# Splitting the token tile into two float32r parts on GpSimd in `attend`: a staging buffer and its semaphores

A Trainium2 kernel in raw Bass, reviewed for correctness before it was run.

## The reference

~~~python
import numpy as np
import jax
import jax.numpy as jnp
def _softmax(x, axis=-1):
    return jax.nn.softmax(x, axis=axis)
def _gelu(x):
    return jax.nn.gelu(x, approximate=True)
def _silu(x):
    return jax.nn.silu(x)
def _sigmoid(x):
    return jax.nn.sigmoid(x)
def _layernorm(x, axis=-1, eps=1e-05):
    m = jnp.mean(x, axis=axis, keepdims=True)
    v = jnp.var(x, axis=axis, keepdims=True)
    return (x - m) / jnp.sqrt(v + eps)
def _scatter_add(tgt, idx, src, axis=0):
    return tgt.at[idx].add(src)
def _segment_sum(src, seg, n):
    return jax.ops.segment_sum(src, seg, n)
kernel_name = 'mk_seq_preln_d1_jaxref_r4_4c3b13'
def setup_inputs(seed: int=0):
    np.random.seed(seed)
    _w = jnp.asarray
    def _L0_attn_setup():
        import jax, jax.numpy as jnp
        import numpy as np
        B, L, D = (8, 1024, 256)
        EPS = 1e-05
        key = jax.random.key(seed)
        ks = jax.random.split(key, 8)
        s = 0.02
        return {'x': jax.random.normal(ks[0], (B, L, D), dtype=jnp.float32), 'decay': jnp.full((D,), 0.9, dtype=jnp.float32), 'Wr': jax.random.normal(ks[1], (D, D), dtype=jnp.float32) * s, 'br': jnp.zeros((D,), dtype=jnp.float32), 'Wg': jax.random.normal(ks[2], (D, D), dtype=jnp.float32) * s, 'bg': jnp.zeros((D,), dtype=jnp.float32), 'Wo': jax.random.normal(ks[3], (D, D), dtype=jnp.float32) * s, 'bo': jnp.zeros((D,), dtype=jnp.float32), 'ln_w': jnp.ones((D,), dtype=jnp.float32), 'ln_b': jnp.zeros((D,), dtype=jnp.float32)}
    _L0_attn_in = _L0_attn_setup()
    def _L0_ffn_setup():
        import jax, jax.numpy as jnp
        import numpy as np
        NUM_HEADS = 16
        TOP_K = 2
        key = jax.random.key(seed)
        ks = jax.random.split(key, 5)
        B, S, D, E = (4, 512, 256, 8)
        scale = 0.02
        return {'x': jax.random.normal(ks[0], (B, S, D), dtype=jnp.float32), 'W_qkv': jax.random.normal(ks[1], (D, 3 * D), dtype=jnp.float32) * scale, 'b_qkv': jnp.zeros((3 * D,), dtype=jnp.float32), 'W_gate': jax.random.normal(ks[2], (D, E), dtype=jnp.float32) * scale, 'b_gate': jnp.zeros((E,), dtype=jnp.float32), 'W_experts': jax.random.normal(ks[3], (E, D, D), dtype=jnp.float32) * scale, 'b_experts': jnp.zeros((E, D), dtype=jnp.float32)}
    _L0_ffn_in = _L0_ffn_setup()
    _d = {'L0_attn_x': _L0_attn_in['x'], 'L0_attn_decay': _L0_attn_in['decay'], 'L0_attn_Wr': _L0_attn_in['Wr'], 'L0_attn_br': _L0_attn_in['br'], 'L0_attn_Wg': _L0_attn_in['Wg'], 'L0_attn_bg': _L0_attn_in['bg'], 'L0_attn_Wo': _L0_attn_in['Wo'], 'L0_attn_bo': _L0_attn_in['bo'], 'L0_attn_ln_w': _L0_attn_in['ln_w'], 'L0_attn_ln_b': _L0_attn_in['ln_b'], 'L0_ffn_W_qkv': _L0_ffn_in['W_qkv'], 'L0_ffn_b_qkv': _L0_ffn_in['b_qkv'], 'L0_ffn_W_gate': _L0_ffn_in['W_gate'], 'L0_ffn_b_gate': _L0_ffn_in['b_gate'], 'L0_ffn_W_experts': _L0_ffn_in['W_experts'], 'L0_ffn_b_experts': _L0_ffn_in['b_experts']}
    _x0 = _d['L0_attn_x']
    _d['L0_attn_x'] = jax.random.normal(jax.random.fold_in(jax.random.key(seed), 1), (4, 2048, 256), dtype=_x0.dtype)
    del _x0
    return _d
def reference(L0_attn_x, L0_attn_decay, L0_attn_Wr, L0_attn_br, L0_attn_Wg, L0_attn_bg, L0_attn_Wo, L0_attn_bo, L0_attn_ln_w, L0_attn_ln_b, L0_ffn_W_qkv, L0_ffn_b_qkv, L0_ffn_W_gate, L0_ffn_b_gate, L0_ffn_W_experts, L0_ffn_b_experts):
    def _L0_attn_ref(x, decay, Wr, br, Wg, bg, Wo, bo, ln_w, ln_b):
        import jax, jax.numpy as jnp
        import numpy as np
        B, L, D = (8, 1024, 256)
        EPS = 1e-05
        b, l, d = x.shape
        decay_factor = jax.nn.sigmoid(decay)
        one_minus = 1.0 - decay_factor
        z = jax.nn.sigmoid(jnp.einsum('bld,ed->ble', x, Wg) + bg)
        x_t_first = jnp.moveaxis(x, 1, 0)
        z_t_first = jnp.moveaxis(z, 1, 0)
        def step(h, inp):
            x_t, z_t = inp
            pred_x = h @ Wr.T + br
            error = x_t - pred_x
            h_new = decay_factor * h + one_minus * (z_t * error)
            return (h_new, h_new)
        h0 = jnp.zeros((b, d), dtype=x.dtype)
        _, ys = jax.lax.scan(step, h0, (x_t_first, z_t_first))
        y = jnp.moveaxis(ys, 0, 1)
        mean = jnp.mean(y, axis=-1, keepdims=True)
        var = jnp.mean(jnp.square(y - mean), axis=-1, keepdims=True)
        y = (y - mean) * jax.lax.rsqrt(var + EPS) * ln_w + ln_b
        return jnp.einsum('bld,ed->ble', y, Wo) + bo
    def _L0_ffn_ref(x, W_qkv, b_qkv, W_gate, b_gate, W_experts, b_experts):
        import jax, jax.numpy as jnp
        import numpy as np
        NUM_HEADS = 16
        TOP_K = 2
        B, S, D = x.shape
        H = NUM_HEADS
        hd = D // H
        E = W_gate.shape[-1]
        qkv = (x @ W_qkv + b_qkv).reshape(B, S, 3, H, hd)
        q, k, v = (qkv[:, :, 0], qkv[:, :, 1], qkv[:, :, 2])
        attn = jnp.einsum('bqhd,bkhd->bhqk', q, k) / jnp.sqrt(jnp.asarray(hd, x.dtype))
        attn = jax.nn.softmax(attn, axis=-1)
        attn_out = jnp.einsum('bhqk,bkhd->bqhd', attn, v).reshape(B, S, D)
        gate = jax.nn.softmax(x @ W_gate + b_gate, axis=-1)
        top_g, top_i = jax.lax.top_k(gate, TOP_K)
        combine = jnp.sum(jax.nn.one_hot(top_i, E, dtype=x.dtype) * top_g[..., None], axis=2)
        expert_out = jnp.einsum('bsd,edf->bsef', x, W_experts) + b_experts
        moe_out = jnp.einsum('bsef,bse->bsf', expert_out, combine)
        return attn_out + moe_out
    x = L0_attn_x
    x = x + _L0_attn_ref(_layernorm(x, axis=-1), L0_attn_decay, L0_attn_Wr, L0_attn_br, L0_attn_Wg, L0_attn_bg, L0_attn_Wo, L0_attn_bo, L0_attn_ln_w, L0_attn_ln_b)
    x = x + _L0_ffn_ref(_layernorm(x, axis=-1), L0_ffn_W_qkv, L0_ffn_b_qkv, L0_ffn_W_gate, L0_ffn_b_gate, L0_ffn_W_experts, L0_ffn_b_experts)
    return x
_drawn_inputs = setup_inputs
def setup_inputs(seed=0):
    import zlib
    import numpy as np
    out = dict(_drawn_inputs(seed))
    spreads = {'L0_attn_decay': (0.8999999761581421, 0.2),
     'L0_attn_br': (0.0, 0.1),
     'L0_attn_bg': (0.0, 0.447),
     'L0_attn_bo': (0.0, 0.1),
     'L0_attn_ln_w': (1.0, 0.2),
     'L0_attn_ln_b': (0.0, 0.1),
     'L0_ffn_b_qkv': (0.0, 0.1),
     'L0_ffn_b_gate': (0.0, 0.1),
     'L0_ffn_b_experts': (0.0, 0.349)}
    factors = {}
    for name, (base, spread) in spreads.items():
        noise = np.random.default_rng([zlib.crc32(name.encode()), seed]).standard_normal(out[name].shape)
        drawn = base * np.exp(spread * noise) if base else spread * noise
        out[name] = jnp.asarray(drawn.astype(out[name].dtype))
    for name, factor in factors.items():
        out[name] = (out[name] * factor).astype(out[name].dtype)
    return out
~~~

## The kernel before

This version passed the check below.

Parts that the change does not touch are left out, as marked.

~~~python
from contextlib import ExitStack, nullcontext
import concourse.bass as bass
from concourse import mybir
F32 = mybir.dt.float32
F32R = mybir.dt.float32r
BF16 = mybir.dt.bfloat16
I32 = mybir.dt.int32
ALU = mybir.AluOpType
ACT = mybir.ActivationFunctionType
AX = mybir.AxisListType
P = 128
B, L, D = 4, 2048, 256
DH = D // P
T = B * L
TILES = T // P
EPS = 1e-5
SPAN = 512
SPANS = T // SPAN
STEPS = 32
CHUNKS = L // STEPS
LANES = B * CHUNKS
GL = LANES // 2
GB = B // 2
SWEEPS = 4
TOLERANCE = 2.0 ** -21
HEADS, HD = 16, 16
E, TOP_K = 8, 2
V_DECAY, V_BR, V_BG, V_LNW, V_LNB, V_BQ, V_BK = range(0, 14, 2)
NVEC = 14
# ... lines 30 to 38 left out
def statistics(nc, vec, own, s, sums, spread, n):
# ... lines 40 to 42 left out
    own.add(nc.vector.tensor_tensor(s["a"][:, 0:n], me, mo, ALU.add))
    own.add(nc.vector.tensor_tensor(s["b"][:, 0:n], me, mo, ALU.subtract))
    own.add(nc.vector.tensor_tensor(s["c"][:, 0:n], qe, qo, ALU.add))
    own.wait(vec)
# ... lines 47 to 71 left out
def normalise_and_gate(nc, k):
    X, gain, drive, vec_in = k["xy"], k["gain"], k["drive"], k["vec"]
    with ExitStack() as ctx:
        sem = lambda name: ctx.enter_context(nc.semaphore(name))
        sb = lambda name, shape, dt=F32: ctx.enter_context(nc.sbuf_tensor(name, shape, dt))
        ps = lambda name, shape, dt=F32: ctx.enter_context(nc.psum_tensor(name, shape, dt))
        PARTS = 8
        PT = TILES // PARTS
# ... lines 80 to 101 left out
        def _(vec):
# ... lines 103 to 113 left out
            def normalised(g, u):
                for j in range(4):
                    ins = nc.vector.tensor_scalar(xn[:, u, j, :], X[:, bass.ds(g * 4 + j, 1), :].rearrange("p o d -> p (o d)"),
                                                  s["mean"][:, bass.ds(g * 4 + j, 1)],
                                                  s["rstd"][:, bass.ds(g * 4 + j, 1)], ALU.subtract, ALU.mult)
                ins.then_inc(xn_ready, 1)
            def second_half(g, u):
                vec.wait_ge(xnT_psum, g + 1)
                nc.vector.tensor_copy(drive[:, 1, bass.ds(g * SPAN, SPAN)], xnT_ps[:, u, 1, :]).then_inc(xnT_ready, 1)
            def gain_and_drive(mine, g):
# ... lines 124 to 128 left out
                for m in range(DH):
                    mine.add(nc.vector.scalar_tensor_tensor(
                        out=drive[:, m, bass.ds(g * SPAN, SPAN)], in0=drive[:, m, bass.ds(g * SPAN, SPAN)],
                        scalar=vec_in[:, V_BR + m:V_BR + m + 1], in1=gain[:, m, bass.ds(g * SPAN, SPAN)],
                        op0=ALU.subtract, op1=ALU.mult))
            def body(g, u, is_first, is_last, ends):
                if not is_last:
                    second_half(g + 1, 1 - u)
                if not ends:
                    normalised(g + 2, u)
                if not is_first:
                    gain_and_drive(Steps(drive_own, g * 4 - 4), g - 1)
            for u in range(2):
# ... lines 142 to 146 left out
        def _(act):
# ... lines 148 to 152 left out
            def first_half(g, u):
                act.wait_ge(xnT_psum, g + 1)
                nc.scalar.activation(drive[:, 0, bass.ds(g * SPAN, SPAN)], xnT_ps[:, u, 0, :], ACT.Identity).then_inc(xnT_act, 1)
            def body(g, u, is_first, is_last, ends):
                if not is_last:
                    first_half(g + 1, 1 - u)
                for m in range(DH):
# ... lines 160 to 165 left out
        def _(pe):
            def turn(g, u):
# ... lines 168 to 172 left out
                ins.then_inc(xnT_psum, 1)
            def body(g, u, is_first, is_last, ends):
                if not is_last:
                    turn(g + 1, 1 - u)
                pe.wait_ge(xnT_ready, g + 1)
# ... lines 178 to 193 left out
def sweep(nc, k, name, count, when=always, first=0):
# ... lines 195 to 197 left out
    gain = k["gain"][:].rearrange("p m (c s) -> p m c s", s=STEPS)
    at_step = lambda a, g, t: a[:, :, g * GL:(g + 1) * GL, bass.ds(t + first, 1)].rearrange("p m c o -> p m (c o)")
    S = STEPS - first
    with ExitStack() as ctx:
        sem = lambda n: ctx.enter_context(nc.semaphore(f"{name}_{n}"))
        sb = lambda n, shape, dt=F32: ctx.enter_context(nc.sbuf_tensor(f"{name}_{n}", shape, dt))
        ps = lambda n, shape, dt=F32: ctx.enter_context(nc.psum_tensor(f"{name}_{n}", shape, dt))
# ... lines 205 to 215 left out
        TURN = 2
        @block.vector
        def _(vec):
            with when(vec), vec.Fori(0, count) as n:
# ... lines 220 to 227 left out
                with vec.Fori(0, S) as t:
                    turn = Steps(own, n * (4 + TURN * S) + 4 + t * TURN)
                    for g in range(2):
# ... lines 231 to 236 left out
                        nc.vector.tensor_tensor(state[:, g, :, :], free[:, g, :, :], bent[:, g, :, :],
                                                ALU.subtract).then_inc(state_ready[g], 1)
                for g in range(2):
                    vec.wait_ge(state_ready[g], (n + 1) * (S + 1))
# ... lines 241 to 253 left out
        def _(act):
# ... lines 255 to 260 left out
            with when(act), act.Fori(0, count) as n:
# ... lines 262 to 264 left out
                with act.Fori(0, S) as t:
                    for g in range(2):
                        act.wait_ge(state_ready[g], n * (S + 1) + t + 2)
                        keep_state(g)
                        nc.scalar.copy(at_step(hist, g, t), state[:, g, :, :]).then_inc(stored[g], 1)
        @block.gpsimd
        def _(pool):
            with when(pool), pool.Fori(0, count) as n:
                with pool.Fori(0, S) as t:
                    for g in range(2):
                        for m in range(DH):
                            pool.wait_ge(kept_ready[g], (n * (S + 1) + t) * DH + m + 1)
                            ins = nc.gpsimd.tensor_tensor(free[:, g, m, :], kept[:, g, m, :], at_step(drive, g, t)[:, m, :], ALU.add)
                        ins.then_inc(free_ready[g], 1)
def prepare_sweeps(nc, k):
    with ExitStack() as ctx:
        wr_in = ctx.enter_context(nc.semaphore("wr_in"))
# ... lines 282 to 291 left out
def look_at_defect(nc, k):
    with ExitStack() as ctx:
        sem = lambda n: ctx.enter_context(nc.semaphore(f"defect_{n}"))
        sb = lambda n, shape, dt=F32: ctx.enter_context(nc.sbuf_tensor(f"defect_{n}", shape, dt))
        size, gap, wide = sb("size", [P, 2, DH, GL]), sb("gap", [P, 2, DH, GL]), sb("wide", [P, 2, DH, GL])
        most, bound, close, all_close = sb("most", [P, DH]), sb("bound", [P, DH]), sb("close", [P, 2, DH, GL]), sb("all_close", [P, 1])
        total = ctx.enter_context(nc.psum_tensor("defect_total", [P, 1], F32))
# ... lines 299 to 301 left out
        def _(vec):
# ... lines 303 to 308 left out
            for g in range(2):
                for m in range(DH):
                    mine.add(nc.vector.tensor_tensor(lanes_of(gap, g)[:, m, :, 1:CHUNKS],
                                                     lanes_of(k["state"], g)[:, m, :, 0:CHUNKS - 1],
                                                     lanes_of(k["start"], g)[:, m, :, 1:CHUNKS], ALU.subtract))
            mine.add(nc.vector.tensor_reduce(most[:], size[:].rearrange("p g m c -> p m g c"), AX.XY, ALU.max))
            mine.wait(vec)
# ... lines 316 to 329 left out
def project_states(nc, k):
    hist = k["xy"][:].rearrange("p t d -> p (t d)").rearrange("p (m t) -> p m t", m=DH)
    vec_in = k["vec"]
    SLOTS = 4
    with ExitStack() as ctx:
        sem = lambda n: ctx.enter_context(nc.semaphore(f"proj_{n}"))
        sb = lambda n, shape, dt=F32: ctx.enter_context(nc.sbuf_tensor(f"proj_{n}", shape, dt))
        ps = lambda n, shape, dt=F32: ctx.enter_context(nc.psum_tensor(f"proj_{n}", shape, dt))
# ... lines 338 to 361 left out
        def _(sp):
# ... lines 363 to 378 left out
            for u in range(SLOTS):
                sp.wait_ge(x1_out[u], 16 * SPANS // SLOTS)
        @block.gpsimd
        def _(pool):
            pool.wait_ge(added_ready, 1)
            with pool.Fori(0, SPANS // SLOTS) as i:
                for u in range(SLOTS):
                    pool.wait_ge(x_in[u], i * 16 + 16)
                    nc.gpsimd.tensor_tensor(x1[:, u, :, :], x1[:, u, :, :], added[:].unsqueeze(1).to_broadcast([P, 4, D]),
                                            ALU.add).then_inc(xb_ready, 1)
        @block.scalar
# ... lines 390 to 432 left out
        def _(vec):
# ... lines 434 to 452 left out
            for q in range(DH):
                nc.vector.tensor_tensor(centred[:, q, :], scaled[:, q, :], o_ps[:, 0, 0, :], ALU.subtract)
            nc.vector.tensor_tensor(added[:], o_ps[:, 1, 0, :], bo[:], ALU.add).then_inc(added_ready, 1)
            vec.wait_ge(root_ready, 1)
# ... lines 457 to 478 left out
def run_block(nc, sems, build_block):
    with nc.Block() as block:
        build_block(block)
    for s in sems:
        nc.gpsimd.sem_clear(s)
    nc.all_engine_barrier()
SAFE = 160.0
Q_PARTS = (0, 0, 1, 0, 2, 1)
K_PARTS = (3, 4, 3, 5, 3, 4)
ROWS = 6 * 16
GH = 4
# ... lines 490 to 497 left out
def shift_by_bound(nc, k, s, m):
    return nc.gpsimd.tensor_tensor(k["qst"][ROWS:ROWS + 3, s, :, :], k["kst"][ROWS:ROWS + 3, s, :, :],
                                   k["shift"][ROWS:ROWS + 3, bass.ds(m * 8 + s * GH, GH)].unsqueeze(2).to_broadcast([3, GH, L]),
                                   ALU.mult)
def project_queries_and_keys(nc, k, b):
    acc, parts, xnT, vec_in = k["acc"], k["parts"], k["xnT"], k["vec"]
    NT, G = L // P, L // SPAN
    with ExitStack() as ctx:
        names = []
        def sem(n):
            names.append(ctx.enter_context(nc.semaphore(f"qk_{n}")))
            return names[-1]
        sb = lambda n, shape, dt=F32: ctx.enter_context(nc.sbuf_tensor(f"qk_{n}", shape, dt))
        ps = lambda n, shape, dt=F32: ctx.enter_context(nc.psum_tensor(f"qk_{n}", shape, dt))
        wqk = sb("wqk", [P, DH, 2 * D])
        free = k["qst"][:].rearrange("p s h t -> p (s h t)").bitcast(F32).rearrange("p (n t) -> p n t", t=SPAN)
        whole = free[:, 0:4, :]
        size = free[:, 4:8, :]
        rest = free[:, 8:12, :]
# ... lines 517 to 521 left out
        q_ps = ps("q_ps", [P, 4, SPAN])
        w_in, x_first, x_rest, own = sem("w_in"), sem("x_first"), sem("x_rest"), sem("own")
        xn_ready, xT_psum, low_ready, high_ready = sem("xn_ready"), sem("xT_psum"), sem("low_ready"), sem("high_ready")
        q_psum, whole_ready, size_ready, rest_ready, second_ready, third_ready = (
# ... lines 526 to 528 left out
        def blocks(block):
            x1v = k["x1"].rearrange("(b j p) d -> p b j d", p=P, j=NT)
            @block.sync
            def _(sp):
                for arrived, lo, hi in ((x_first, 0, 4), (x_rest, 4, NT)):
                    sp.dma_start(acc[:, lo:hi, :], x1v[:, bass.ds(b, 1), lo:hi, :].rearrange("p b j d -> p (b j) d")).then_inc(arrived, 16)
                sp.dma_start(wqk[:], k["in_wqkv"].rearrange("(k p) e -> p k e", p=P)[:, :, 0:2 * D]).then_inc(w_in, 16)
            @block.scalar
            def _(act):
# ... lines 538 to 541 left out
                for g in range(G):
                    at = slice(g * SPAN, (g + 1) * SPAN)
                    for o in range(4):
# ... lines 545 to 547 left out
                        if g:
                            act.wait_ge(rest_ready, n - 3)
                            act.wait_ge(peaks_ready, g)
                        nc.scalar.activation(whole[:, o, :], q_ps[:, o, :], ACT.Identity, bias=vec_in[:, v:v + 1])
                        nc.scalar.activation(parts[:, 3 * (o // 2), o % 2, at], q_ps[:, o, :],
                                             ACT.Identity, bias=vec_in[:, v:v + 1]).then_inc(whole_ready, 1)
                        nc.scalar.activation(size[:, o, :], q_ps[:, o, :], ACT.Abs, bias=vec_in[:, v:v + 1]).then_inc(size_ready, 1)
                        if o == 1 and g + 1 < G:
                            low_half(g + 1)
            @block.gpsimd
            def _(pool):
                for n in range(4 * G):
                    g, o = n // 4, n % 4
                    at, first = slice(g * SPAN, (g + 1) * SPAN), 3 * (o // 2)
                    pool.wait_ge(second_ready, n + 1)
                    nc.gpsimd.tensor_tensor(parts[:, first + 2, o % 2, at], rest[:, o, :],
                                            parts[:, first + 1, o % 2, at], ALU.subtract).then_inc(third_ready, 1)
            @block.tensor
            def _(pe):
# ... lines 567 to 594 left out
            def _(vec):
                mine = Steps(own)
                def normalise(g):
                    if g:
                        vec.wait_ge(xT_psum, g)
                    for j in range(4):
                        t = b * NT + (g * 4 + j)
                        ins = nc.vector.tensor_scalar(xn[:, j, :], acc[:, g * 4 + j, :], k["mean1"][:, bass.ds(t, 1)],
                                                      k["rstd1"][:, bass.ds(t, 1)], ALU.subtract, ALU.mult)
                    ins.then_inc(xn_ready, 1)
                def high_half(g):
                    vec.wait_ge(xT_psum, g + 1)
                    nc.vector.tensor_copy(xnT[:, 1, g * SPAN:(g + 1) * SPAN], xT_ps[:, g % 2, 1, :]).then_inc(high_ready, 1)
                    if g + 1 < G:
                        normalise(g + 1)
                vec.wait_ge(x_first, 16)
                normalise(0)
                vec.wait_ge(x_rest, 16)
                high_half(0)
                for g in range(G):
                    at = slice(g * SPAN, (g + 1) * SPAN)
                    for o in range(4):
                        n, first = 4 * g + o, 3 * (o // 2)
                        vec.wait_ge(whole_ready, n + 1)
                        if g:
                            vec.wait_ge(third_ready, n - 3)
                        nc.vector.tensor_tensor(rest[:, o, :], whole[:, o, :], parts[:, first, o % 2, at],
                                                ALU.subtract).then_inc(rest_ready, 1)
                        vec.wait_ge(rest_ready, n + 1)
                        nc.vector.tensor_copy(parts[:, first + 1, o % 2, at], rest[:, o, :]).then_inc(second_ready, 1)
                        if o == 1 and g + 1 < G:
                            high_half(g + 1)
# ... lines 627 to 644 left out
def route_and_project_values(nc, k):
    acc, values, xnT, share = k["acc"], k["values"], k["xnT"], k["share"]
    NT, G = L // P, L // SPAN
    with ExitStack() as ctx:
        names = []
        def sem(n):
            names.append(ctx.enter_context(nc.semaphore(f"v_{n}")))
            return names[-1]
        sb = lambda n, shape, dt=F32: ctx.enter_context(nc.sbuf_tensor(f"v_{n}", shape, dt))
        ps = lambda n, shape, dt=F32: ctx.enter_context(nc.psum_tensor(f"v_{n}", shape, dt))
# ... lines 655 to 663 left out
        def blocks(block):
            @block.sync
            def _(sp):
# ... lines 667 to 669 left out
                sp.wait_ge(arrived, load_stacks(nc, k, sp, 0, 0, arrived))
            @block.gpsimd
            def _(pool):
                shift_by_bound(nc, k, 0, 0)
            @block.scalar
# ... lines 675 to 691 left out
                            ins = nc.tensor.matmul(v_ps[:, n % 2, j, :], xnT[:, q, t * P:(t + 1) * P], wv[:, q, :],
                                                   start=(q == 0), stop=(q == DH - 1))
                    ins.then_inc(v_psum, 1)
                pe.wait_ge(shareT_ready, 1)
                for g in range(G):
                    if g >= 2:
                        pe.wait_ge(b_taken, g - 1)
                    for j in range(4):
                        for r in range(4):
                            at = slice(32 * r, 32 * r + 32)
                            ins = nc.tensor.matmul(b_ps[at, g % 2, j, :], shareT[at, 4 * g + j, :], bexp[at, :], start=True, stop=True)
                    ins.then_inc(b_psum, 1)
            @block.vector
            def _(vec):
                mine = Steps(own)
                def take_values(n):
                    vec.wait_ge(v_psum, n + 1)
                    nc.vector.tensor_tensor(values[:, 2 * n:2 * n + 2, :, 0:HD],
                                            v_ps[:, n % 2, :, :].rearrange("p j (h d) -> p j h d", d=HD),
                                            bv[:].rearrange("p (h d) -> p h d", d=HD).unsqueeze(1).to_broadcast([P, 2, HEADS, HD]),
                                            ALU.add).then_inc(v_taken, 1)
                def then(ins):
                    mine.add(ins)
                    mine.wait(vec)
                spread = lambda a: a[:].unsqueeze(2).to_broadcast([P, NT, E])
                vec.wait_ge(l_psum, 1)
                then(nc.vector.tensor_tensor(pr[:], l_ps[:], k["bgate"][:].unsqueeze(1).to_broadcast([P, NT, E]), ALU.add))
                then(nc.vector.tensor_reduce(top[:], pr[:], AX.X, ALU.max))
                nc.vector.tensor_tensor(lg[:], pr[:], spread(top), ALU.subtract).then_inc(lg_ready, 1)
                vec.wait_ge(w_in, 48)
                take_values(0)
                take_values(1)
                vec.wait_ge(ex_ready, 1)
                then(nc.vector.tensor_reduce(tot[:], ex[:], AX.X, ALU.add))
                then(nc.vector.reciprocal(inv[:], tot[:]))
                then(nc.vector.tensor_tensor(pr[:], ex[:], spread(inv), ALU.mult))
                take_values(2)
                take_values(3)
                full = [P, NT, E, E]
                each, other = pr[:].unsqueeze(3).to_broadcast(full), pr[:].unsqueeze(2).to_broadcast(full)
                mine.add(nc.vector.tensor_tensor(more[:], other, each, ALU.is_gt))
                then(nc.vector.tensor_tensor(same[:], other, each, ALU.is_equal))
                then(nc.vector.tensor_tensor(same[:], same[:], k["lower"][:].unsqueeze(1).to_broadcast(full), ALU.mult))
                take_values(4)
                take_values(5)
                then(nc.vector.tensor_tensor(more[:], more[:], same[:], ALU.add))
                then(nc.vector.tensor_reduce(rank[:], more[:], AX.X, ALU.add))
                then(nc.vector.scalar_tensor_tensor(out=share[:, :, 0:E], in0=rank[:], scalar=TOP_K - 0.5, in1=pr[:],
                                                    op0=ALU.is_lt, op1=ALU.mult))
                nc.vector.transpose(shareT[:].rearrange("p t c -> p (t c)"), share[:].rearrange("p t c -> p (t c)")).then_inc(shareT_ready, 1)
                take_values(6)
                take_values(7)
                for g in range(G):
                    vec.wait_ge(b_psum, g + 1)
                    nc.vector.tensor_tensor(acc[:, 4 * g:4 * g + 4, :], b_ps[:, g % 2, :, :], acc[:, 4 * g:4 * g + 4, :],
                                            ALU.add).then_inc(b_taken, 1)
        run_block(nc, names, blocks)
class Maxima:
    QT = L // P
    def __init__(self, nc, k, s, sem, s_ps, n_ps, room):
        self.nc, self.k, self.s, self.s_ps, self.n_ps = nc, k, s, s_ps, n_ps
        n = GH * self.QT
        self.big, self.neg = room[:, 0:n], room[:, n:2 * n]
        self.rows, self.left = room[0:n, SPAN:SPAN + P], room[0:n, SPAN + P:SPAN + 2 * P]
        self.three = room[0:n, 2 * SPAN:2 * SPAN + 3 * P // 2].bitcast(BF16).rearrange("n (i t) -> n i t", i=3)
        self.m_psum, self.m_taken, self.neg_ready, self.n_psum, self.m_own, self.three_ready, self.moved = (
            sem(x) for x in ("m_psum", "m_taken", "neg_ready", "n_psum", "m_own", "three_ready", "moved"))
    def tensor(self, pe):
        nc, k, s = self.nc, self.k, self.s
        flat = lambda a: a[0:ROWS, s, :, :].rearrange("r h t -> r (h t)")
        pe.sem_inc(self.m_taken, 1)
        with pe.Fori(0, GH * self.QT) as n:
            pe.wait_ge(self.m_taken, n + 1)
            for c in range(4):
                ins = nc.tensor.matmul(self.s_ps[:, c // 2, c % 2, :], flat(k["qst"])[:, bass.ds(n * P, P)],
                                       flat(k["kst"])[:, bass.ds((n // self.QT) * L + c * SPAN, SPAN)], start=True, stop=True)
            ins.then_inc(self.m_psum, 1)
        pe.wait_ge(self.neg_ready, 1)
        nc.tensor.transpose(self.n_ps, self.neg, k["ident"][:]).then_inc(self.n_psum, 1)
        pe.wait_ge(self.moved, 48)
    def vector(self, vec):
        nc = self.nc
        with vec.Fori(0, GH * self.QT) as n:
            vec.wait_ge(self.m_psum, n + 1)
            nc.vector.tensor_reduce(self.big[:, bass.ds(n, 1)], self.s_ps[:, 0:2, :, :], AX.XYZ, ALU.max).then_inc(self.m_taken, 1)
        vec.wait_ge(self.m_taken, GH * self.QT + 1)
        nc.vector.tensor_scalar(self.neg, self.big, -1.0, None, ALU.mult).then_inc(self.neg_ready, 1)
        mine = Steps(self.m_own)
        rows, left, three = self.rows, self.left, self.three
        vec.wait_ge(self.n_psum, 1)
        mine.add(nc.vector.tensor_copy(rows, self.n_ps))
        mine.wait(vec)
        mine.add(nc.vector.tensor_copy(three[:, 0, :], rows))
        mine.wait(vec)
        mine.add(nc.vector.tensor_tensor(left, rows, three[:, 0, :], ALU.subtract))
        mine.wait(vec)
        mine.add(nc.vector.tensor_copy(three[:, 1, :], left))
        mine.wait(vec)
        nc.vector.tensor_tensor(three[:, 2, :], left, three[:, 1, :], ALU.subtract).then_inc(self.three_ready, 1)
    def sync(self, sp):
        sp.wait_ge(self.three_ready, 1)
        for i in range(3):
            sp.dma_start(self.k["qst"][ROWS + i:ROWS + i + 1, self.s, :, :].rearrange("o h (t c) -> o (h t) c", c=P),
                         self.three[:, i, :]).then_inc(self.moved, 16)
        sp.wait_ge(self.moved, 48)
PIECES = tuple((x_part, w_part, q) for x_part, w_part in ((0, 0), (0, 1), (1, 0)) for q in range(DH))
PIECES_AFTER = (0, 0, 2, 2, 2, 2, 2, 2, 2, 2, 2, 1, 1, 1, 1, 2)
PIECES_AFTER_IN_LAST = (0, 0, 2, 2, 2, 2, 2, 2, 2, 2, 2, 2, 2, 2, 0, 0)
TURN_AFTER = 1
def attend(nc, k, s, hp):
    qst, kst, acc, share = k["qst"], k["kst"], k["acc"], k["share"]
    KT, UNITS, QS = L // P, 2 * (L // P), L // SPAN
    VC = HD + 1
    when = unless(k["ranged"])
    with ExitStack() as ctx:
        names = []
        def sem(n):
            names.append(ctx.enter_context(nc.semaphore(f"att{s}_{n}")))
            return names[-1]
        sb = lambda n, shape, dt=F32: ctx.enter_context(nc.sbuf_tensor(f"att{s}_{n}", shape, dt))
        ps = lambda n, shape, dt=F32: ctx.enter_context(nc.psum_tensor(f"att{s}_{n}", shape, dt))
        probs = sb("probs", [P, 4, 2, SPAN])
        mixed = sb("mixed", [P, SPAN])
        vg = sb("vg", [P, KT, GH, VC])
        xt = sb("xt", [P, 2, 2, DH, P], F32R)
        wp = sb("wp", [P, 2, DH, 2 * D], F32R)
        inv, out = sb("inv", [P, 4 * GH]), sb("out", [P, 4 * GH, HD])
        s_ps = ps("s_ps", [P, 3, 2, SPAN])
        pv_ps, x_ps = ps("pv_ps", [P, SPAN]), ps("x_ps", [P, SPAN])
        s_psum, exp_done, pv_done, mixed_ready, turned, own, vg_ready, xt_ready, e_psum, x_taken, arrived, shifted = (
            sem(n) for n in ("s_psum", "exp_done", "pv_done", "mixed_ready", "turned", "own", "vg_ready", "xt_ready",
                             "e_psum", "x_taken", "arrived", "shifted"))
        maxima = Maxima(nc, k, s, sem, s_ps, x_ps[0:GH * (L // P), 0:P], probs[:].rearrange("p u h t -> p (u h t)"))
        NT = SPAN // P
        TAKEN = NT + 1
        t_pair = 2 * (hp * 2 + s)
        w_ready, x_first = sem("w_ready"), sem("x_first")
        def query_spans(eng, body):
            body(0, True, False)
            with eng.Fori(1, QS - 1) as it:
                body(it, False, False)
            body(QS - 1, False, True)
        def blocks(block):
            @block.sync
            def _(sp):
                with when(sp):
                    maxima.sync(sp)
                stacks = load_stacks(nc, k, sp, 1 - s, hp if s == 0 else 1 - hp, arrived)
                sp.wait_ge(w_ready, 2)
                load_experts(k, sp, hp * 2 + 1 if s == 0 else 2 - hp * 2).then_inc(arrived, 16)
                sp.wait_ge(arrived, stacks + 16)
            @block.gpsimd
            def _(pool):
                def tiles(it, is_first):
                    for n in range(NT):
                        t = it * NT + n
                        if n >= 2 or not is_first:
                            pool.wait_ge(e_psum, t - 1)
                        tokens = k["xnT"][:, :, bass.ds(t * P, P)]
                        nc.gpsimd.tensor_copy(xt[:, n % 2, 0, :, :], tokens).then_inc(x_first, 1)
                        pool.wait_ge(x_first, t + 1)
                        nc.gpsimd.tensor_tensor(xt[:, n % 2, 1, :, :], tokens, xt[:, n % 2, 0, :, :].bitcast(F32),
                                                ALU.subtract).then_inc(xt_ready, 1)
                tiles(0, True)
                pool.wait_ge(xt_ready, NT)
                shift_by_bound(nc, k, 1 - s, hp if s == 0 else 1 - hp).then_inc(shifted, 1)
                pool.wait_ge(shifted, 1)
                with pool.Fori(1, QS) as it:
                    tiles(it, False)
            @block.tensor
            def _(pe):
                with when(pe):
                    maxima.tensor(pe)
                def scores(it, u, is_first=False):
                    if u >= 3:
                        pe.wait_ge(exp_done, it * UNITS + u - 2)
                    elif not is_first:
                        pe.wait_ge(exp_done, it * UNITS - UNITS + (31, 32, 30)[u])
                    kt, pair = u // 2, u % 2
                    for h in range(2):
                        ins = nc.tensor.matmul(s_ps[:, u % 3, h, :], kst[0:ROWS + 3, s, 2 * pair + h, kt * P:(kt + 1) * P],
                                               qst[0:ROWS + 3, s, 2 * pair + h, bass.ds(it * SPAN, SPAN)], start=True, stop=True)
                    ins.then_inc(s_psum, 1)
                def scores_ahead(it, u, is_last):
                    if u < UNITS:
                        scores(it, u)
                    elif not is_last:
                        scores(it + 1, u - UNITS)
                def turn_back(it):
                    pe.wait_ge(mixed_ready, it)
                    pe.wait_ge(x_taken, it * TAKEN - 1)
                    for c in range(4):
                        ins = nc.tensor.transpose(x_ps[:, c * P:(c + 1) * P], mixed[:, c * P:(c + 1) * P], k["ident"][:])
                    ins.then_inc(turned, 1)
                def experts(it, piece, is_first):
                    n, i = piece // len(PIECES), piece % len(PIECES)
                    if i == 0:
                        pe.wait_ge(xt_ready, it * NT + n + 1)
                        if n == 0 and is_first:
                            pe.wait_ge(w_ready, 2)
                        if n or not is_first:
                            pe.wait_ge(x_taken, it * TAKEN + n)
                    x_part, w_part, q = PIECES[i]
                    ins = nc.tensor.matmul(x_ps[:], xt[:, n % 2, x_part, q, :], wp[:, w_part, q, :],
                                           start=(i == 0), stop=(i == len(PIECES) - 1))
                    if i == len(PIECES) - 1:
                        ins.then_inc(e_psum, 1)
                def body(it, is_first, is_last):
                    if is_first:
                        for u in range(3):
                            scores(it, u, True)
                    for kt in range(KT):
                        scores_ahead(it, 2 * kt + 3, is_last)
                        pe.wait_ge(exp_done, it * UNITS + 2 * kt + 2)
                        if kt == 0:
                            if is_first:
                                pe.wait_ge(vg_ready, 1)
                            else:
                                pe.wait_ge(mixed_ready, it)
                        for h in range(GH):
                            ins = nc.tensor.matmul(pv_ps[32 * h:32 * h + VC, :], vg[:, kt, h, :],
                                                   probs[:, (2 * kt + h // 2) % 4, h % 2, :], start=(kt == 0), stop=(kt == KT - 1))
                        ins.then_inc(pv_done, 1)
                        if kt < KT - 1:
                            scores_ahead(it, 2 * kt + 4, is_last)
                        if kt == TURN_AFTER and not is_first:
                            turn_back(it)
                        pieces = PIECES_AFTER_IN_LAST if is_last else PIECES_AFTER
                        for piece in range(sum(pieces[:kt]), sum(pieces[:kt + 1])):
                            experts(it, piece, is_first)
                    scores_ahead(it, 2 * KT + 2, is_last)
                nc.tensor.matmul(pv_ps[:], k["zero"][0:ROWS, :], kst[0:ROWS, s, 0, 0:SPAN], start=True, stop=True)
                query_spans(pe, body)
                turn_back(QS)
            @block.scalar
            def _(act):
                nc.scalar.copy(wp[:, 0, :, :], k["wpair"][:]).then_inc(w_ready, 1)
                def body(it, is_first, is_last):
                    for u in range(UNITS):
                        act.wait_ge(s_psum, it * UNITS + u + 1)
                        if u >= 4 or not is_first:
                            act.wait_ge(pv_done, it * KT + u // 2 - 1)
                        nc.scalar.activation(probs[:, u % 4, :, :], s_ps[:, u % 3, :, :], ACT.Exp,
                                             scale=HD ** -0.5).then_inc(exp_done, 1)
                query_spans(act, body)
            @block.vector
            def _(vec):
                nc.vector.tensor_copy(vg[:], k["values"][:, :, bass.ds(hp * 8 + s * 4, 4), :]).then_inc(vg_ready, 1)
                vec.wait_ge(w_ready, 1)
                nc.vector.tensor_tensor(wp[:, 1, :, :], k["wpair"][:], wp[:, 0, :, :].bitcast(F32), ALU.subtract).then_inc(w_ready, 1)
                with when(vec):
                    maxima.vector(vec)
                def empty_products(it):
                    vec.wait_ge(pv_done, it * KT + KT)
                    nc.vector.tensor_copy(mixed[:], pv_ps[:]).then_inc(mixed_ready, 1)
                def take_turned(mine, it):
                    vec.wait_ge(turned, it)
                    heads = x_ps[:].rearrange("p (g e) -> p g e", e=32)
                    mine.add(nc.vector.reciprocal(inv[:], heads[:, :, HD]))
                    mine.wait(vec)
                    nc.vector.tensor_tensor(out[:], heads[:, :, 0:HD], inv[:].unsqueeze(2).to_broadcast([P, 4 * GH, HD]),
                                            ALU.mult).then_inc(x_taken, 1)
                    vec.wait_ge(x_taken, it * TAKEN)
                    at = acc[:, bass.ds(it * 4 - 4, 4), bass.ds(hp * P + s * 64, GH * HD)]
                    mine.add(nc.vector.tensor_tensor(at, at, out[:].rearrange("p (c h) d -> p c (h d)", c=4), ALU.add))
                    mine.wait(vec)
                def body(it, is_first, is_last):
                    mine = Steps(own, 0 if is_first else it * (NT + 2) - 2)
                    if not is_first:
                        take_turned(mine, it)
                    for n in range(NT):
                        t = it * NT + n
                        at = acc[:, bass.ds(t, 1), :].rearrange("p o d -> p (o d)")
                        if n == NT - 1 and not is_last:
                            empty_products(it)
                        vec.wait_ge(e_psum, t + 1)
                        for e in range(2):
                            ins = nc.vector.scalar_tensor_tensor(
                                out=at, in0=x_ps[:, e * D:(e + 1) * D],
                                scalar=share[:, bass.ds(t, 1), bass.ds(t_pair + e, 1)].rearrange("p o c -> p (o c)"),
                                in1=at, op0=ALU.mult, op1=ALU.add)
                            if e == 0:
                                mine.add(ins)
                                mine.wait(vec)
                        ins.then_inc(x_taken, 1)
                        vec.wait_ge(x_taken, it * TAKEN + n + 1)
                    if is_last:
                        empty_products(it)
# ... lines 980 to 982 left out
def store_batch(nc, k, b):
    with ExitStack() as ctx:
        stored = ctx.enter_context(nc.semaphore("batch_stored"))
# ... lines 986 to 994 left out
def load_ffn_constants(nc, k):
    with ExitStack() as ctx:
        arrived = ctx.enter_context(nc.semaphore("ffn_arrived"))
# ... lines 998 to 1015 left out
def feed_forward(nc, k):
    with ExitStack() as ctx:
        sb = lambda n, shape, dt=F32: ctx.enter_context(nc.sbuf_tensor(n, shape, dt))
# ... lines 1019 to 1038 left out
def build(nc, io):
    with ExitStack() as ctx:
        sb = lambda name, shape, dt=F32: ctx.enter_context(nc.sbuf_tensor(name, shape, dt))
# ... lines 1042 to 1047 left out
        with ExitStack() as scan:
            sb2 = lambda name, shape, dt=F32: scan.enter_context(nc.sbuf_tensor(name, shape, dt))
            k["xy"] = sb2("xy", [P, TILES, D])
            inner = scan.enter_context(ExitStack())
            sb2 = lambda name, shape, dt=F32: inner.enter_context(nc.sbuf_tensor(name, shape, dt))
# ... lines 1053 to 1067 left out
def kernel(L0_attn_x, L0_attn_decay, L0_attn_Wr, L0_attn_br, L0_attn_Wg, L0_attn_bg, L0_attn_Wo, L0_attn_bo,
# ... lines 1069 to 1101 left out
    io = {n: nc.dram_tensor(n, a.shape, mybir.dt.from_np(a.dtype), kind="ExternalInput").ap() for n, a in arrays.items()}
    io["out"] = nc.dram_tensor("out", (T, D), F32, kind="ExternalOutput").ap()
    io["x1"] = nc.dram_tensor("x1", (T, D), F32).ap()
# ... lines 1105 to 1108 left out
~~~

## The change

The expert matmuls need each token tile as a rounded float32r part and a residual. GpSimd now first copies the dynamically addressed slice of `xnT` into a fixed fp32 buffer `whole`, writes the rounded part into `xt`, and forms the residual from `whole`. One semaphore, `copied`, counts both copies of a tile. A wait on `xt_ready` keeps `whole` intact until the previous tile's subtraction has finished.

~~~diff
--- before.py
+++ after.py
@@ -813,8 +813,9 @@
         probs = sb("probs", [P, 4, 2, SPAN])
         mixed = sb("mixed", [P, SPAN])
         vg = sb("vg", [P, KT, GH, VC])
         xt = sb("xt", [P, 2, 2, DH, P], F32R)
+        whole = sb("whole", [P, DH, P])
         wp = sb("wp", [P, 2, DH, 2 * D], F32R)
         inv, out = sb("inv", [P, 4 * GH]), sb("out", [P, 4 * GH, HD])
         s_ps = ps("s_ps", [P, 3, 2, SPAN])
         pv_ps, x_ps = ps("pv_ps", [P, SPAN]), ps("x_ps", [P, SPAN])
@@ -824,9 +825,9 @@
         maxima = Maxima(nc, k, s, sem, s_ps, x_ps[0:GH * (L // P), 0:P], probs[:].rearrange("p u h t -> p (u h t)"))
         NT = SPAN // P
         TAKEN = NT + 1
         t_pair = 2 * (hp * 2 + s)
-        w_ready, x_first = sem("w_ready"), sem("x_first")
+        w_ready, copied = sem("w_ready"), sem("copied")
         def query_spans(eng, body):
             body(0, True, False)
             with eng.Fori(1, QS - 1) as it:
                 body(it, False, False)
@@ -846,13 +847,16 @@
                     for n in range(NT):
                         t = it * NT + n
                         if n >= 2 or not is_first:
                             pool.wait_ge(e_psum, t - 1)
+                        if n or not is_first:
+                            pool.wait_ge(xt_ready, t)
+                        first, second = xt[:, n % 2, 0, :, :], xt[:, n % 2, 1, :, :]
                         tokens = k["xnT"][:, :, bass.ds(t * P, P)]
-                        nc.gpsimd.tensor_copy(xt[:, n % 2, 0, :, :], tokens).then_inc(x_first, 1)
-                        pool.wait_ge(x_first, t + 1)
-                        nc.gpsimd.tensor_tensor(xt[:, n % 2, 1, :, :], tokens, xt[:, n % 2, 0, :, :].bitcast(F32),
-                                                ALU.subtract).then_inc(xt_ready, 1)
+                        nc.gpsimd.tensor_copy(whole[:], tokens).then_inc(copied, 1)
+                        nc.gpsimd.tensor_copy(first, tokens).then_inc(copied, 1)
+                        pool.wait_ge(copied, 2 * t + 2)
+                        nc.gpsimd.tensor_tensor(second, whole[:], first.bitcast(F32), ALU.subtract).then_inc(xt_ready, 1)
                 tiles(0, True)
                 pool.wait_ge(xt_ready, NT)
                 shift_by_bound(nc, k, 1 - s, hp if s == 0 else 1 - hp).then_inc(shifted, 1)
                 pool.wait_ge(shifted, 1)
~~~

## The check

The check is the build for the chip, then a run in the instruction-level simulator with its race detector on. The run must end, and the outputs must be finite and agree with the reference within bounds. The ways it can end:

A. it passes
B. a data race: two accesses to the same memory (SBUF, PSUM or DRAM) that nothing orders, a PSUM bank conflict among them
C. a semaphore race: a wait that different increments can meet, or an increment or clear that is not ordered with a wait and can change what the wait sees
D. deadlock or hang: instructions wait on each other for ever, whether the build finds the cycle, the simulator stops, or the run times out
E. NaN or inf turns up in an output or on the way
F. wrong values: finite, but they differ from the reference by more than the check allows
G. a read of memory that was never written or still holds another tile's data, or an access out of bounds
H. the build refuses the kernel: no space, an operand or instruction that the hardware rules do not allow, or a check of the builder such as low-precision accumulation
I. the chip stops the program with an error

## The review, before the run

**`whole`, the new single buffer.** Only GpSimd touches it. The read of tile t is `tensor_tensor(second, whole[:], first.bitcast(F32), ...)`, after `pool.wait_ge(copied, 2 * t + 2)`. By then exactly 2t+2 increments of `copied` have been issued, so the wait needs every one of them, and the order in which the two copies finish does not matter.

The next overwrite must follow that read. `if n or not is_first: pool.wait_ge(xt_ready, t)` demands t finished subtractions, which are all those of tiles 0 to t-1. Only tile 0 skips it, and nothing has used the buffer yet. The previous `attend` ended with the block's end and the barrier in `run_block`.

**Counts over the trips.** `tiles(0, True)` covers t = 0..3 with thresholds 2, 4, 6, 8 on `copied` and none, 1, 2, 3 on `xt_ready`. The `Fori(1, QS)` trips cover t = 4..15. At t = 4 the waits are `xt_ready` 4, `e_psum` 3 and `copied` 10. At t = 15 they are 15, 14 and 32. Each tile adds two to `copied` and one to `xt_ready`, so nothing drifts. `copied` is made by `sem`, so it enters `names` and `run_block` clears it. The old `x_first` had no reader outside the replaced lines; the three omitted lines at the end of `attend` are unlikely to name it.

**`xt` slots.** NT is 4, so `n % 2` equals t % 2 across trips. Before refilling a slot, GpSimd waits `e_psum` at t-1, so TensorE has finished tile t-2. TensorE reads after `xt_ready` at `it * NT + n + 1`. The increment is still on the subtraction, which itself follows both copies. The read of `first` in that subtraction is also covered by `copied`.

**Deadlock.** The new wait names only earlier GpSimd subtractions, each already issued. TensorE needs `xt_ready` t-1 to finish tile t-2, and GpSimd has supplied it before it waits on `e_psum` t-1. There is no cycle.

**Shapes, dtypes, numerics.** `tokens`, `whole`, `first` and `second` are all [128, 2, 128]. `whole` is fp32, as `xnT` likely is, since the old subtraction paired it with a bitcast to F32. An fp32 copy keeps the values, so the residual is unchanged. Every element of `whole` is written before it is read. GpSimd touches no PSUM here.

**Expressions.** `2 * t` multiplies a loop expression from the left. `t_pair = 2 * (hp * 2 + s)` already does so, apparently with a runtime `hp`.

**SBUF space.** This deserves the least trust, because some allocations are not shown. `whole` costs 1,024 bytes per partition.
- In `attend`: `probs` 16,384, `mixed` 2,048, `vg` 4,352, `xt` 4,096, `wp` 8,192, `inv` and `out` 1,088, which is 36,160 in all.
- Held across it, inferred from use: `qst` and `kst` 65,536, `parts` 49,152, `acc` 16,384, `values` 17,408, `xnT` 16,384, `wpair` 4,096, `share` 2,048. With roughly 1.7 KB of small constants this is about 172,700.

The sum is about 208,900 before the change and 209,900 after. The Trainium skill's SBUF page gives about 208 KiB usable, or 212,992 bytes. Some 3 KB should remain, unless a hidden tensor of that size exists. The reuse of `qst` and `probs` as scratch elsewhere agrees with a tight but not full memory.

**Time.** One extra 256-element copy per tile on GpSimd is small and cannot make the run time out.

Chances: A 0.86, B 0.02, C 0.02, D 0.01, E 0.005, F 0.015, G 0.01, H 0.055, I 0.005.

Forecast: A

## The result

The version passed the check.

## An earlier try

An earlier version of this change failed with a data race:

~~~text
RaceCondition: Single-core race (core 0)
WRITE(att0_whole) without proper synchronization with prior op READ(att0_whole) which is Pool instruction #680, but this WRITE is only synchronized with Pool instructions through #679.
Prior Instruction I-3090 :  PL TensorTensor wait:S[att0_copied]>=2 out=[dt.float32r@att0_xt_set+256:[[1024, 128], [1, 256]]] in=[dt.float32@att0_whole_set:[[256, 128], [1, 256]], dt.float32@att0_xt_set:[[1024, 128], [1, 256]]] op=AluOpType.subtract  update:S[att0_xt_ready]++1
Current Instruction I-3091 :  PL TensorCopy out=[dt.float32@att0_whole_set:[[256, 128], [1, 256]]] in=[dt.float32@xnT_set+128:[[4096, 128], [2048, 2], [1, 128]]]  update:S[att0_copied]++1
~~~

From that version to this one:

~~~diff
--- before.py
+++ after.py
@@ -842,18 +842,20 @@
                 load_experts(k, sp, hp * 2 + 1 if s == 0 else 2 - hp * 2).then_inc(arrived, 16)
                 sp.wait_ge(arrived, stacks + 16)
             @block.gpsimd
             def _(pool):
                 def tiles(it, is_first):
                     for n in range(NT):
                         t = it * NT + n
                         if n >= 2 or not is_first:
                             pool.wait_ge(e_psum, t - 1)
+                        if n or not is_first:
+                            pool.wait_ge(xt_ready, t)
                         first, second = xt[:, n % 2, 0, :, :], xt[:, n % 2, 1, :, :]
                         tokens = k["xnT"][:, :, bass.ds(t * P, P)]
                         nc.gpsimd.tensor_copy(whole[:], tokens).then_inc(copied, 1)
                         nc.gpsimd.tensor_copy(first, tokens).then_inc(copied, 1)
                         pool.wait_ge(copied, 2 * t + 2)
                         nc.gpsimd.tensor_tensor(second, whole[:], first.bitcast(F32), ALU.subtract).then_inc(xt_ready, 1)
                 tiles(0, True)
                 pool.wait_ge(xt_ready, NT)
                 shift_by_bound(nc, k, 1 - s, hp if s == 0 else 1 - hp).then_inc(shifted, 1)
~~~

## Why

The riskiest place is the single buffer `whole`, which every tile writes again. Two lines order it.

**The read comes after the write.** `pool.wait_ge(copied, 2 * t + 2)` stands before the subtraction. Each tile issues two copies, so 2t+2 is every increment issued so far, and neither copy can be missing when the wait passes. A threshold of `2 * t + 1` would let the subtraction start with one of the two copies unfinished (not run).

**The next write comes after the read.** `pool.wait_ge(xt_ready, t)` requires the subtractions of tiles 0 to t-1. The earlier try decides this point. It lacked this wait and its guard, and the diff between the two versions consists of those two lines alone.

The report names the subtraction with `wait:S[att0_copied]>=2`. That is 2·0+2, tile 0 of the first trip. The copy that follows reads `xnT_set+128`, which is tile 1 at P = 128. For n = 1 on the first trip the guard `if n >= 2 or not is_first:` skips the `e_psum` wait, so no wait stood between that read and that write. Both are Pool instructions, and program order alone did not satisfy the detector: the write was "only synchronized with Pool instructions through #679", and the read was #680.

From tile 2 on, `e_psum` at t-1 covers tiles up to t-2 and not tile t-1. The subtraction of tile t-1 would still have been open there, except at tile 4, where `pool.wait_ge(xt_ready, NT)` after `tiles(0, True)` already covers tile 3; the report stops at tile 1, so this is counted from the code.

**Small slips around the new wait (not run).** The guard `n >= 2` would leave tile 1 exactly as in the earlier try. A threshold of `t - 1` would leave the last subtraction unordered, except at tile 4, which the wait after `tiles(0, True)` covers. A threshold of `t + 1` would make GpSimd wait for its own later instruction, a deadlock.

**No cycle.** The wait names only subtractions that stand earlier in GpSimd's own stream. Before GpSimd waits for `e_psum` at t-1 it has already issued the `xt_ready` increments that TensorE needs for tile t-2.

**Counts across trips.** t runs 0 to 15, `copied` rises by two a tile and `xt_ready` by one. `copied` is made by `sem`, so `run_block` clears it before the next use.

**`xt` slots.** TensorE's reads of tile t-2 are covered by `e_psum`. Its reads of tile t start after the increment on the subtraction, which follows both copies.

**Values.** The tool text shows `whole` and `xnT` as float32, so the staged copy leaves the residual unchanged. The build accepted the extra 1,024 bytes per partition.

The evidence does not settle how much SBUF is left, or whether the staging buffer gains anything in time.

## On a chip

The pass says nothing about timing on a chip, and no chip run is shown. The Trainium skill's GPSIMD Engine Reference says consecutive Pool instructions are no barrier between Q7 cores, though a core serves its own 16 partitions in order; so whether the earlier try's same-partition overwrite would have gone wrong on silicon stays open, and the added wait makes the question moot for `whole`.

## The review in hindsight

The forecast was right. The step that decided it was the check of the overwrite of `whole`: the review quoted `if n or not is_first: pool.wait_ge(xt_ready, t)`, read it as "all those of tiles 0 to t-1", and noted that only tile 0 skips it. The earlier try, which lacked that line, failed at tile 1, so the review tested the right place first.

It also treated two instructions on one engine as needing a wait, where it could have been content with program order.

The place it trusted least, SBUF space, held. Its sum for `attend` itself is right from the shapes printed. The persistent buffers were inferred and marked as such, so the remaining 3 KB is an estimate that the pass does not confirm beyond the fact that the kernel fits.

## What to carry to other kernels

When a change stages data through a single buffer inside a loop, check both directions: the read after the write, and the next trip's write after that read. Do this even when one engine issues all of it, since the race detector did not accept Pool program order as ordering. Test a wait with a slot distance, such as `e_psum` at t-1 for two slots, against the new buffer's own distance: it does not protect a buffer with one slot. Count the first trips separately, where guards skip waits.
